# A change to a kernel

A Trainium2 kernel in raw Bass. Each change is traced through the code before it is run; then its result is given, and at the end why.

## The inputs

From the reference program:

~~~python
kernel_name = 'mk_xattn_ffn_d2_seqx_r4_875f87'
~~~

The reference program's inputs, by name, type and shape:

~~~text
x: float32 [8, 256, 256]
ctx_1024: float32 [8, 256, 256]
mask_BxSxS2_bf0: bool [8, 256, 256]
L0_xattn_Wq: float32 [256, 256]
L0_xattn_Wk: float32 [256, 256]
L0_xattn_Wv: float32 [256, 256]
L0_xattn_Wout: float32 [256, 256]
L0_xattn_b_out: float32 [256]
L0_ffn_Wg: float32 [256, 16]
L0_ffn_bg: float32 [16]
L0_ffn_bias: float32 [16]
L0_ffn_W1: float32 [16, 256, 512]
L0_ffn_b1: float32 [16, 512]
L0_ffn_W2: float32 [16, 512, 256]
L0_ffn_b2: float32 [16, 256]
L1_xattn_Wq: float32 [256, 256]
L1_xattn_bq: float32 [256]
L1_xattn_Wk: float32 [256, 256]
L1_xattn_bk: float32 [256]
L1_xattn_Wv: float32 [256, 256]
L1_xattn_bv: float32 [256]
L1_xattn_Wo: float32 [256, 256]
L1_xattn_bo: float32 [256]
L1_ffn_ln_g: float32 [256]
L1_ffn_ln_b: float32 [256]
L1_ffn_Wr: float32 [256, 7]
L1_ffn_W1: float32 [7, 256, 1024]
L1_ffn_W3: float32 [7, 256, 1024]
L1_ffn_W2: float32 [7, 1024, 256]
L1_ffn_W1s: float32 [256, 1024]
L1_ffn_W3s: float32 [256, 1024]
L1_ffn_W2s: float32 [1024, 256]
~~~

## The kernel

This version passes the check below. Parts that the changes do not touch are left out, as marked.

~~~python
from contextlib import ExitStack, contextmanager
import numpy as np
import concourse.bass as bass
from concourse import mybir
F32 = mybir.dt.float32
F32R = mybir.dt.float32r
BF16 = mybir.dt.bfloat16
I32 = mybir.dt.int32
U32 = mybir.dt.uint32
U8 = mybir.dt.uint8
ALU = mybir.AluOpType
ACT = mybir.ActivationFunctionType
AX = mybir.AxisListType
P = 128
B, S, D = 8, 256, 256
T = B * S
NT = T // P
TPB = S // P
DC = D // P
H = 16
DK = D // H
HPC = P // DK
LN_EPS = 1e-5
# ... lines 24 to 26 left out
KS = len(STACK_Q) * DK
G = 4
# ... lines 29 to 31 left out
MASKED = -1e30
# ... lines 33 to 39 left out
E1, F1, CAP = 7, 1024, 732
FC1 = F1 // P
W1C = 2 * DC * P + D
XT = -(-CAP // P)
# ... lines 44 to 46 left out
OUT_OF_RANGE = 1e6
@contextmanager
def signals(nc, resting):
    mine = []
    def signal(name):
        mine.append(nc.alloc_semaphore(name=name))
        return mine[-1]
    yield signal
    nc.clear_and_free_semaphores(mine)
    again = [nc.alloc_semaphore(name=s.name + "_rest", num=s.num) for s in mine]
    while resting:
        nc.release_semaphore(resting.pop())
    resting += again
def alloc(nc, ctx):
    def sb(name, shape, dt=F32):
        return ctx.enter_context(nc.sbuf_tensor(name, shape, dt))
    m = {"resting": []}
    m["xres"] = sb("xres", [P, NT, D])
    m["mv"] = sb("mv", [P, NT, 2])
    m["rstd"] = sb("rstd", [P, NT])
    m["ident"] = sb("ident", [P, P])
    m["identb"] = sb("identb", [P, P], BF16)
    m["ones"] = sb("ones", [P, P], BF16)
    m["before"] = sb("before", [P, P], BF16)
    m["minus"] = sb("minus", [P, G, S], BF16)
    m["gate"] = sb("gate", [P, 2, NT])
    m["slot"] = sb("slot", [P, 2, NT], U32)
    m["slot_back"] = sb("slot_back", [P, 2, NT], U32)
# ... lines 75 to 80 left out
LAST_ROWS = slice((B - 1) * TPB, NT)
# ... lines 82 to 93 left out
def load_stack(eng, stack, j, parts_dram, w, n, loaded, only=range(PARTS)):
# ... lines 95 to 97 left out
        src = parts_dram[w, bass.ds(n, 1), part].rearrange("n c (d h) s -> d (n c) (h s)", h=HPC)
# ... lines 99 to 112 left out
        last = act.activation(kv["vals"][:, f * TPB:(f + 1) * TPB], src.rearrange("p (t h d) -> p t h d", t=TPB, h=H), ACT.Copy)
# ... lines 114 to 116 left out
def free(u):
    return u + 1
def ready(u, n=0):
    return u + 1 + n
def attend_block(nc, m, a, layer, W, parts_dram, vals, fill, ctxT, x=None, masks=None, ye=None, constants=False, ahead=None, router=None):
# ... lines 122 to 124 left out
    kept = ye is not None
    ctx = ExitStack()
    with ctx:
        def sb(name, shape, dt=F32):
            return ctx.enter_context(nc.sbuf_tensor(f"{name}_{layer}", shape, dt))
        signal = ctx.enter_context(signals(nc, m["resting"]))
        def sem(name):
            return signal(f"{name}_{layer}")
        pool_stepped, pool_steps = sem("pool_stepped"), [0]
        measured = sem("measured")
        def sems(name, n=2):
            return [sem(f"{name}{j}") for j in range(n)]
# ... lines 137 to 154 left out
        mv = sb("mv", [P, TPB, 2])
# ... lines 156 to 160 left out
        rstd = sb("rstd", [P, NT])
# ... lines 162 to 164 left out
        hT = sb("hT", [P, 2, DC, S])
# ... lines 166 to 169 left out
            back = sb("back", [P, B, TPB, 2, D])
# ... lines 171 to 177 left out
        ps = ctx.enter_context(nc.psum_tensor(f"att_ps_{layer}", [P, 8, 512], F32))
        SB, TB, OB, MB, XB = 0, 2, 4, 6, 7
# ... lines 180 to 185 left out
        spread_ready, root_ready = sem("spread_ready"), sem("root_ready")
        var_ready, root_made = sem("var_ready"), sem("root_made")
        ident_ready, minus_ready, identb_ready = sem("ident_ready"), sem("minus_ready"), sem("identb_ready")
        h_ready, h_turned, hT_ready = sem("h_ready"), sem("h_turned"), sem("hT_ready")
# ... lines 190 to 198 left out
        o_turned, normed = sem("o_turned"), sem("normed")
# ... lines 200 to 203 left out
        FEED, NORM = 2, 3
# ... lines 205 to 324 left out
                sp.dma_start(m["xres"][:, tiles], x[:, tiles]).then_inc(x_loaded[part], 16)
# ... lines 326 to 396 left out
        def _(pool):
# ... lines 398 to 428 left out
            if constants:
                pool.memset(m["ident"][:], 0.0)
                pool.drain()
                pool.affine_select(out=m["ident"][:], in_=m["ident"][:], compare_op=ALU.not_equal, fill=1.0,
                                   base=0, pattern=[[-1, P]], channel_multiplier=1).then_inc(ident_ready, 1)
                pool.memset(m["minus"][:], 0.0)
                for part in range(2):
                    pool.drain()
                    last = pool.affine_select(out=m["minus"][:], in_=m["minus"][:], compare_op=ALU.not_equal, fill=-1.0,
                                              base=-(KS + part * G), pattern=[[-1, G], [0, S]], channel_multiplier=1)
                last.then_inc(minus_ready, 1)
                pool.tensor_copy(m["identb"][:], m["ident"][:]).then_inc(identb_ready, 1)
            if causal:
                pool.memset(later[:], 0.0)
                pool.drain()
                for t in range(TPB):
                    pool.affine_select(out=later[:, 0, t], in_=later[:, 0, t], compare_op=ALU.is_ge, fill=MASKED,
                                       base=t * P, pattern=[[-1, S]], channel_multiplier=1)
                    last = pool.affine_select(out=later[:, 1, t], in_=later[:, 1, t], compare_op=ALU.is_ge, fill=MASKED,
                                              base=-t * P, pattern=[[1, S]], channel_multiplier=-1)
# ... lines 449 to 451 left out
            if constants:
# ... lines 453 to 455 left out
                pool.affine_select(out=m["before"][:], in_=m["before"][:], compare_op=ALU.is_gt, fill=0.0,
                                   base=0, pattern=[[1, P]], channel_multiplier=-1)
# ... lines 458 to 507 left out
        def _(dve):
# ... lines 509 to 521 left out
            def reduce(at, u):
# ... lines 523 to 534 left out
                src = ps[:, unit_bank(at, u), :].rearrange("p (h k) -> p h k", h=heads)[:, :, 0:keys(qt)]
# ... lines 536 to 569 left out
                moved = dve.tensor_copy(m["mv"][:, bass.ds(n * TPB, TPB), :], mv[:])
# ... lines 571 to 686 left out
        def _(act):
# ... lines 688 to 744 left out
            def batch(n, j, r, first, last):
                for g in range(NG):
# ... lines 747 to 753 left out
                    for x0 in range(G):
                        slot = g * G + x0
# ... lines 756 to 1011 left out
def route_block(nc, m, layer, E, a, hall, router, shared=None, biases=None, rows=None, w2=None, kv=None):
    ctx = ExitStack()
    with ctx:
        def sb(name, shape, dt=F32):
            return ctx.enter_context(nc.sbuf_tensor(f"{name}_r{layer}", shape, dt))
        signal = ctx.enter_context(signals(nc, m["resting"]))
        def sem(name):
            return signal(f"{name}_r{layer}")
        def sems(name, n=2):
            return [sem(f"{name}{j}") for j in range(n)]
        capped = layer == 1
        N2 = 2 * NT
        wr, w_loaded = router["wr"], router["loaded"]
        bias = lng = router["table"]
        hn = sb("hn", [P, B, TPB, D]) if capped else None
        hT = sb("hT", [P, 2, DC, S])
        across = sb("across", [E, B, S])
        logits = sb("logits", [P, NT, E])
        left = sb("left", [P, NT, E])
        fall = sb("fall", [P, E])
        rise = sb("rise", [P, E])
# ... lines 1033 to 1035 left out
        best = sb("best", [P, 2, NT])
        key = sb("key", [P, NT, E])
        keymax = sb("keymax", [P, NT])
        pick = sb("pick", [P, 2, NT, E], BF16)
        counted = sb("counted", [P, E])
        firsts = sb("firsts", [P, E], BF16)
        work = sb("work", [P, N2, E])
# ... lines 1043 to 1047 left out
        base = sb("base", [P, E])
        past = sb("past", [P, NB0, E])
        owner = sb("owner", [P, NB0])
        pos = sb("pos", [P, N2])
        home = sb("home", [P, N2])
        kept = sb("kept", [P, N2])
        slotf = sb("slotf", [P, N2])
        e2 = sb("e2", [P, NT])
        ps = ctx.enter_context(nc.psum_tensor(f"route_ps_{layer}", [P, 8, 512], F32))
        TB, LB, RB, CB, WB = 0, 2, 4, 5, 6
        QUARTERS = 1 if capped else 4
        BQ, TQ = B // QUARTERS, NT // QUARTERS
        const_ready = sem("const_ready")
        var_ready, root_ready = sem("var_ready"), sem("root_ready")
        h_ready, turned, hT_ready = sem("h_ready"), sems("turned"), sems("hT_ready")
        rows_stored = sem("rows_stored")
        logits_made = sems("logits_made")
        across_made, across_ready = sem("across_made"), sem("across_ready")
        gap_ready, gap_exp = sem("gap_ready"), sem("gap_exp")
        logits_taken, picked = sem("logits_taken"), sem("picked")
        totals_made, ranks_made, firsts_ready = sem("totals_made"), sem("ranks_made"), sem("firsts_ready")
# ... lines 1069 to 1074 left out
        def _(sp):
# ... lines 1076 to 1093 left out
            if shared:
                sw, sw_loaded = shared
                sp.dma_start(sw[:], a["W_1"][0].rearrange("f p n -> p f n")).then_inc(sw_loaded, 16)
        @block.gpsimd
        def _(pool):
            def small(out, pattern, base=0, channel=0):
                return pool.iota(out, pattern=pattern, base=base, channel_multiplier=channel,
                                 allow_small_or_imprecise_dtypes=True)
# ... lines 1102 to 1141 left out
        def _(pe):
# ... lines 1143 to 1152 left out
            ranks = ps[:, RB, 0:N2 * E].rearrange("p (c t e) -> p c t e", c=2, t=NT)
            def rank(q):
                pe.wait_ge(picked, q + 1)
                lo, hi = q * TQ, (q + 1) * TQ
                pe.matmul(ranks[:, :, lo:hi], m["before"][:], pick[:, :, lo:hi], start=q == 0, stop=False, skip_group_check=True)
                for t in range(lo, min(hi, NT - 1)):
                    n = NT - 1 - t
                    pe.matmul(ranks[:, :, t + 1:NT], m["ones"][:], pick[:, :, t].unsqueeze(2).to_broadcast([P, 2, n, E]),
                              start=False, stop=False, skip_group_check=True)
# ... lines 1162 to 1212 left out
        def _(dve):
            dve.tensor_scalar(m["rstd"][:, LAST_ROWS], m["mv"][:, LAST_ROWS, 1], LN_EPS, None, ALU.add).then_inc(var_ready, 1)
# ... lines 1215 to 1218 left out
            def norm(n):
                if n == B - 1:
                    dve.wait_ge(root_ready, 1)
                    dve.reciprocal(m["rstd"][:, LAST_ROWS], m["rstd"][:, LAST_ROWS])
                    dve.drain()
                for t in range(TPB):
                    k = n * TPB + t
                    last = dve.tensor_scalar(hn[:, n, t, :] if capped else hall[:, k], m["xres"][:, k], m["mv"][:, k:k + 1, 0], m["rstd"][:, k:k + 1],
                                             ALU.subtract, ALU.mult)
                if capped:
                    dve.drain()
                    dve.tensor_tensor(hn[:, n], hn[:, n], lng[:, 0].unsqueeze(1).to_broadcast([P, TPB, D]), ALU.mult)
                    dve.drain()
                    last = dve.tensor_tensor(hall[:, n * TPB:(n + 1) * TPB], hn[:, n], lng[:, 1].unsqueeze(1).to_broadcast([P, TPB, D]), ALU.add)
                last.then_inc(h_ready, 1)
            def then(ins):
                dve.drain()
            def pick_two(q):
                tiles = slice(q * TQ, (q + 1) * TQ)
                def over_tiles(ap):
                    return ap.unsqueeze(1).to_broadcast([P, TQ, E])
                def over_experts(ap):
                    return ap.unsqueeze(2).to_broadcast([P, TQ, E])
# ... lines 1242 to 1249 left out
                src = logits
                for c in range(2):
# ... lines 1252 to 1258 left out
                    else:
# ... lines 1260 to 1262 left out
                        src = left
                gap = dve.tensor_tensor(e2[:, tiles], best[:, 1, tiles], best[:, 0, tiles], ALU.subtract)
# ... lines 1265 to 1277 left out
            picks = pick[:].rearrange("p c t e -> p (c t) e")
# ... lines 1279 to 1294 left out
            then(dve.tensor_scalar(m["gate"][:, 0], e2[:], 1.0, None, ALU.add))
            then(dve.reciprocal(m["gate"][:, 0], m["gate"][:, 0]))
            then(dve.tensor_tensor(m["gate"][:, 1], m["gate"][:, 0], e2[:], ALU.mult))
            dve.wait_ge(ranks_made, 1)
            ranks = ps[:, RB, 0:N2 * E].rearrange("p (n e) -> p n e", n=N2)
            if capped:
# ... lines 1301 to 1304 left out
                gates = m["gate"][:].rearrange("p c t -> p (c t)")
                then(dve.tensor_tensor(gates, gates, kept[:], ALU.mult))
                then(dve.tensor_tensor(home[:], slotf[:], kept[:], ALU.mult))
                dve.tensor_copy(m["slot_back"][:].rearrange("p c t -> p (c t)"), home[:])
                then(dve.tensor_scalar(kept[:], kept[:], -OUT_OF_RANGE, OUT_OF_RANGE, ALU.mult, ALU.add))
                then(dve.tensor_tensor(slotf[:], slotf[:], kept[:], ALU.add))
                dve.tensor_copy(m["slot"][:].rearrange("p c t -> p (c t)"), slotf[:])
# ... lines 1312 to 1315 left out
                dve.tensor_copy(m["slot_back"][:].rearrange("p c t -> p (c t)"), pos[:])
# ... lines 1317 to 1321 left out
def experts0_block(nc, m, a, rows, ye, b1, b2, b_loaded, w2_sb, w2_loaded, W, ahead, kv, parts_dram):
    ctx = ExitStack()
    with ctx:
        def sb(name, shape, dt=F32):
            return ctx.enter_context(nc.sbuf_tensor(f"{name}_e0", shape, dt))
        signal = ctx.enter_context(signals(nc, m["resting"]))
        def sem(name):
            return signal(f"{name}_e0")
        def sems(name, n):
            return [sem(f"{name}{j}") for j in range(n)]
# ... lines 1332 to 1345 left out
        ps = ctx.enter_context(nc.psum_tensor("e0_ps", [P, 8, 512], F32))
        XB, HB, YB, OB = 0, 2, 4, 6
# ... lines 1348 to 1367 left out
        def _(sp):
# ... lines 1369 to 1376 left out
            loaded = ahead["loaded"]
# ... lines 1378 to 1388 left out
        def _(pool):
            flat = kv["ctx"][:].rearrange("p f c s -> p (f c s)")
            one = DC * S
            left = flat[:, 0:one]
# ... lines 1393 to 1425 left out
        def _(act):
# ... lines 1427 to 1440 left out
            def hide(i, j):
                n = RING * i + j
                e = act.value_load(m["block_expert"][0:1, bass.ds(n, 1)], min_val=0, max_val=E0 - 1)
                act.wait_ge(hid_made, ready(n, MADE))
                act.wait_ge(y_made, free(n) + Y_MADE - 2)
# ... lines 1446 to 1449 left out
            def store(i, j):
                n = RING * i + j
                act.wait_ge(y_ready, ready(n, 2))
# ... lines 1453 to 1466 left out
        def _(dve):
# ... lines 1468 to 1480 left out
            for k in range(0, 2 * NT, MARKS):
                some, t = slice(k, k + MARKS), k % NT
                dve.tensor_tensor(in_block[:, some], m["count"][:, 0:NB0].unsqueeze(1).to_broadcast([P, MARKS, NB0]),
                                  blk[:, some].unsqueeze(2).to_broadcast([P, MARKS, NB0]), ALU.is_equal).then_inc(blocks_marked, 1)
# ... lines 1485 to 1487 left out
                dve.tensor_tensor(tokens[:, some, 1], in_block[:, some],
                                  m["tile_of"][:, t:t + MARKS].unsqueeze(2).to_broadcast([P, MARKS, NB0]), ALU.mult).then_inc(tiles_ready, 1)
# ... lines 1490 to 1492 left out
            dve.scalar_tensor_tensor(out=owner[:], in0=ps[:, OB, NB0:2 * NB0], scalar=float(P), in1=carried[:],
                                     op0=ALU.mult, op1=ALU.add).then_inc(owners_ready, 1)
            dve.wait_ge(b_loaded, 32)
            def take_rows(i, j):
                n = RING * i + j
                dve.wait_ge(turned, ready(n, TURNED))
                dve.wait_ge(hid_made, free(n))
                dve.tensor_copy(xT[:, j % 2].rearrange("p c s -> p (c s)"), ps[:, XB + j % 2, 0:DC * P]).then_inc(xT_ready, 1)
            def take_sums(i, j):
                n = RING * i + j
                e = dve.value_load(m["block_expert"][0:1, bass.ds(n, 1)], min_val=0, max_val=E0 - 1)
                dve.wait_ge(y_made, ready(n, Y_MADE))
                dve.wait_ge(y_stored[j], 16 * (i + 1))
                dve.tensor_tensor(y[:, j], ps[:, YB + j % 2, 0:D], b2[:, bass.ds(e, 1), :].rearrange("p a d -> p (a d)"),
                                  ALU.add).then_inc(y_ready, 1)
# ... lines 1508 to 1518 left out
        def _(pe):
# ... lines 1520 to 1522 left out
            def turn(i, j):
                n = RING * i + j
                pe.wait_ge(x_loaded[j], 16 * (i + 1))
                pe.wait_ge(xT_ready, free(n))
# ... lines 1527 to 1529 left out
            def first(i, j):
                n = RING * i + j
                pe.wait_ge(w_loaded[j], 16 * (i + 1))
                pe.wait_ge(xT_ready, ready(n, 2))
                pe.wait_ge(hid_ready, free(n))
# ... lines 1535 to 1540 left out
            def second(i, j, e):
                n = RING * i + j
                pe.wait_ge(hid_ready, ready(n, 2))
                pe.wait_ge(y_ready, free(n))
# ... lines 1545 to 1573 left out
            turn(0, 0)
            turn(0, 1)
            first(0, 0)
            pe.wait_ge(w2_loaded, 16 * W2_LOADS)
# ... lines 1578 to 1584 stand in the diff
            return ctx.enter_context(nc.sbuf_tensor(f"{name}_e1", shape, dt))
        signal = ctx.enter_context(signals(nc, m["resting"]))
        def sem(name):
            return signal(f"{name}_e1")
        def sems(name, n=2):
            return [sem(f"{name}{j}") for j in range(n)]
        ROUNDS = XT // 2
        UN = 2 * FC1
        w = sb("w", [P, 2, W1C])
        wp = sb("wp", [P, 2, 2, W1C], F32R)
        swp = sb("swp", [P, FC1, 2, W1C], F32R)
        x = sb("x", [P, XT, D])
        staged = sb("staged", [P, DC, XT * P])
        xT = sb("xT", [P, 2, DC, XT * P], F32R)
        act_a = sb("act_a", [P, 2, HALF])
        hid = sb("hid", [P, 2, HALF])
# ... lines 1601 to 1612 stand in the diff
        first_done, silu_ready, mixed = sem("first_done"), sem("silu_ready"), sem("mixed")
        hid_high, hid_cut, second_done = sem("hid_high"), sem("hid_cut"), sem("second_done")
        y_taken = [sem("y_taken_scalar"), sem("y_taken_vector")]
        y_stored, y_free = sem("y_stored"), sem("y_free")
        back_loaded, joined, out_stored = [sems(f"back_loaded{n}_") for n in range(NT // 2)], sem("joined"), sem("out_stored")
        block = ctx.enter_context(nc.Block())
        chunks = a["W_1"].rearrange("e f p n -> (e f) p n")
        SHARED = [range(n * NT // 4, (n + 1) * NT // 4) for n in range(4)]
        FIRST = 2
        class Lot:
            def __init__(self, v, tiles=None):
                self.v, self.tiles = v, tiles
                self.count = XT if tiles is None else len(tiles)
# ... lines 1626 to 1630 left out
        S0, S1 = Lot(0, SHARED[0]), Lot(1, SHARED[1])
        S2, S3 = Lot(AFTER, SHARED[2]), Lot(AFTER + 1, SHARED[3])
        def lots(eng, body):
            body(S0, None, S1, None)
            body(S1, lambda c: c, Lot(FIRST), S0)
            body(Lot(FIRST), lambda c: FC1 + c, Lot(FIRST + 1), S1)
            with eng.Fori(FIRST + 1, AFTER) as v:
                body(Lot(v), lambda c: (v - FIRST + 1) * FC1 + c, Lot(v + 1), Lot(v - 1))
            body(S2, None, S3, Lot(AFTER - 1))
            body(S3, None, None, S2)
        def routed(v, c):
            return (v - FIRST) * FC1 + c
        def weights(lot, c, q):
# ... lines 1644 to 1652 stand in the diff
        def halves(lot, half):
            return slice(lot.first_row[half], lot.first_row[half] + lot.count // 2 * P)
        def staged_by(lot, half):
            return ((half + 1) * (lot.count // 2) - 1) // 2
        @block.sync
        def _(sp):
# ... lines 1659 to 1664 stand in the diff
                             hall[:, t:t + XT // 2]).then_inc(shared_stored, 16)
            def body(lot, row, following, previous):
                v = lot.v
                if lot is S0 or lot in (S2, S3):
                    return
                if lot is S1:
                    load(FIRST, 0, row(FC1))
# ... lines 1672 to 1676 left out
                sp.wait_ge(x_turned, following.round0 + 1)
                sp.dma_start(x[:], xe[bass.ds((v + 1 - FIRST) * CAP, XT * P), :].rearrange("(n p) d -> p n d", p=P)).then_inc(x_loaded, 16)
                if lot is not S1:
                    for c in range(2, FC1 + 1):
# ... lines 1681 to 1683 left out
            last = S3.tiles[0]
            for p in range(last // 2):
                sp.wait_ge(joined, p + 1)
                sp.dma_start(dst[:, 2 * p:2 * p + 2], m["xres"][:, 2 * p:2 * p + 2]).then_inc(out_stored, 16)
            sp.wait_ge(joined, last // 2 + 1)
            sp.dma_start(dst[:, last:NT], m["xres"][:, last:NT]).then_inc(out_stored, 16)
# ... lines 1690 to 1695 stand in the diff
                        pool.wait_ge(slots_filled[t % 2], 16 * ((c * NT + t) // 2))
                    pool.indirect_dma_start(xe, bass.IndirectOffsetOnAxis(ap=m["slot"][:, c, t:t + 1], axis=0),
                                            hall[:, t, :], None, bounds_check=xe.shape[0] - 1,
                                            oob_is_err=False).then_inc(slots_filled[t % 2], 16)
            primed(pool, y_free)
            with pool.Fori(0, E1) as e:
# ... lines 1702 to 1704 left out
                pool.dma_start(ye[bass.ds(e * CAP, full), :].rearrange("(n p) d -> p n d", p=P), y[:, 0:XT - 1]).then_inc(y_stored, 16)
                pool.dma_start(ye[bass.ds(e * CAP + full, LAST), :], y[0:LAST, XT - 1]).then_inc(y_stored, 16)
                pool.wait_ge(y_stored, 32 * (e + 1))
                pool.sem_inc(y_free, 1)
            for t in range(NT):
                for c in range(2):
                    if t:
                        pool.wait_ge(back_loaded[(t - 1) // 2][c], 16 * ((t - 1) % 2 + 1))
                    pool.indirect_dma_start(back[:, t, c], None, ye,
                                            bass.IndirectOffsetOnAxis(ap=m["slot_back"][:, c, t:t + 1], axis=0)).then_inc(back_loaded[t // 2][c], 16)
        @block.scalar
# ... lines 1716 to 1727 stand in the diff
                act.activation(xT[:, 0, :, halves(lot, half)], staged[:, :, halves(lot, half)], ACT.Copy).then_inc(x_high, 1)
            def take_y(lot, bank):
                act.wait_ge(second_done, ready(lot.v * UN + UN - 2 + bank, 4))
                last = act.activation(y[:, 2 * bank:2 * bank + 2].rearrange("p n d -> p (n d)"), ps[:, YB + bank], ACT.Copy)
                if bank == 1:
                    last.then_inc(y_taken[0], 1)
            rows_high(S0, 0)
            rows_high(S0, 1)
            def body(lot, row, following, previous):
                v = lot.v
                for u in range(UN):
                    k, n = v * UN + u, lot.rows[u % 2]
                    act.wait_ge(first_done, ready(k, 1))
                    act.wait_ge(mixed, free(k))
                    act.activation(act_a[:, u % 2, 0:n], ps[:, AB + u % 2, 0:n], ACT.Silu).then_inc(silu_ready, 1)
                    act.wait_ge(mixed, ready(k, 2))
                    act.wait_ge(second_done, k + 3)
# ... lines 1745 to 1750 stand in the diff
                        shared_high(u // 2 + 1)
                    elif u == UN - 2 and lot is S1:
                        weights_high(FIRST, 0)
                    elif u % 2 == 0 and not lot.tiles:
                        weights_high(v, u // 2 + 1)
                    if following:
                        if u == UN - 1:
                            rows_high(following, 1)
                if lot.tiles:
                    act.sem_inc(y_taken[0], 1)
                else:
                    act.wait_ge(y_free, before(v - FIRST))
                    take_y(lot, 0)
            lots(act, body)
        @block.vector
        def _(dve):
            lead(dve, w_cut, 2)
# ... lines 1768 to 1773 stand in the diff
            def weights_rest(v, c):
                dve.wait_ge(w_high, ready(routed(v, c)))
# ... lines 1776 to 1781 stand in the diff
                dve.drain()
                dve.wait_ge(x_high, ready(lot.v * 2 + half))
                rows = halves(lot, half)
                dve.tensor_tensor(xT[:, 1, :, rows], staged[:, :, rows], xT[:, 0, :, rows].bitcast(F32), ALU.subtract).then_inc(x_cut, 1)
            def shared_joins(lot, lo, hi):
                xt = m["xres"][:, lot.tiles[lo]:lot.tiles[lo] + hi - lo].rearrange("p n d -> p (n d)")
                return dve.tensor_tensor(xt, xt, ps[:, YB + lo // 2:YB + hi // 2].rearrange("p b f -> p (b f)"), ALU.add)
            def routed_join(tiles):
                for c in range(2):
                    for t in tiles:
                        xt = m["xres"][:, t]
                        dve.scalar_tensor_tensor(out=xt, in0=back[:, t, c], scalar=m["gate"][:, c, t:t + 1], in1=xt, op0=ALU.mult, op1=ALU.add)
                    if c == 0:
                        dve.drain()
            def finish(lot):
                v = lot.v
                if lot.tiles:
                    dve.drain()
                    dve.wait_ge(second_done, ready(v * UN + UN - 2, 4))
                    shared_joins(lot, 0, 2)
                    dve.wait_ge(second_done, ready(v * UN + UN - 1, 4))
                    shared_joins(lot, 2, lot.count).then_inc(y_taken[1], 1)
                else:
                    dve.wait_ge(second_done, ready(v * UN + UN - 1, 4))
# ... lines 1806 to 1817 stand in the diff
                    k, n = v * UN + u, lot.rows[u % 2]
                    dve.drain()
                    dve.wait_ge(silu_ready, ready(k))
                    dve.tensor_tensor(hid[:, u % 2, 0:n], act_a[:, u % 2, 0:n], ps[:, BB + u % 2, 0:n], ALU.mult).then_inc(mixed, 1)
                    dve.wait_ge(hid_high, ready(k))
                    dve.tensor_tensor(hidp[:, u % 2, 1, 0:n], hid[:, u % 2, 0:n], hidp[:, u % 2, 0, 0:n].bitcast(F32),
# ... lines 1824 to 1829 stand in the diff
                        shared_rest(u // 2 + 1)
                    elif u == UN - 2 and lot is S1:
                        weights_rest(FIRST, 0)
                    elif u % 2 == 0 and not lot.tiles:
                        weights_rest(v, u // 2 + 1)
                    if following:
                        if turns(lot, u, following) is not None:
                            stage(following, turns(lot, u, following))
                        if u == UN - 1:
                            rows_rest(following, 1)
                    else:
                        if u % 2:
                            for loaded in back_loaded[u // 2]:
                                dve.wait_ge(loaded, 32)
                            routed_join((u - 1, u))
                            if u < lot.tiles[0]:
# ... lines 1846 to 1853 left out
        @block.tensor
        def _(pe):
            lead(pe, x_turned, 1)
            lead(pe, first_done, 1)
# ... lines 1858 to 1863 stand in the diff
                    if r == 0:
                        pe.wait_ge(x_loaded, 16 * (lot.v - FIRST + 1))
                pe.wait_ge(x_staged, free(lot.round0 + r))
                for c in range(DC):
                    for t in range(2):
                        last = pe.transpose(ps[:, XB, (2 * c + t) * P:(2 * c + t + 1) * P], src[:, 2 * r + t, c * P:(c + 1) * P], m["ident"][:])
                last.then_inc(x_turned, 1)
            def first(lot, u):
                v, c, half = lot.v, u // 2, u % 2
                t0, n = lot.first_row[half], lot.rows[half]
                if half == 0 and lot is S0:
                    pe.wait_ge(sw_cut, ready(c))
                elif half == 0 and not lot.tiles:
                    pe.wait_ge(w_cut, ready(routed(v, c), 2))
                if c == 0:
                    pe.wait_ge(x_cut, ready(v * 2 + half))
                pe.wait_ge(mixed, free(v * UN + u))
# ... lines 1881 to 1886 left out
            def second(lot, u):
                v, c, half = lot.v, u // 2, u % 2
                pe.wait_ge(hid_cut, ready(v * UN + u))
                if u == 0:
                    for taken in y_taken:
                        pe.wait_ge(taken, before(v))
                for t in range(lot.count // 2):
                    tile = half * (lot.count // 2) + t
                    rows = min(P, lot.rows[half] - t * P)
                    out = ps[0:rows, YB + tile // 2, tile % 2 * D:(tile % 2 + 1) * D]
                    for q, (pw, px) in enumerate(PASSES):
                        last = pe.matmul(out, hidp[:, u % 2, px, t * P:t * P + rows], weights(lot, c, pw)[:, 2 * DC * P:],
# ... lines 1899 to 1906 stand in the diff
                    if u:
# ... lines 1908 to 1913 stand in the diff
                    second(lot, UN - 1)
            lots(pe, body)
def two_layers(nc, a, out):
    with ExitStack() as ctx:
        m = alloc(nc, ctx)
        rows0 = nc.dram_tensor("rows0", (T, D), F32, kind="Internal").ap()
        xe1 = nc.dram_tensor("rows1", (ROWS1, D), F32, kind="Internal").ap()
        ye0 = nc.dram_tensor("done0", (ROWS0, D), F32, kind="Internal").ap()
        ye1 = nc.dram_tensor("done1", (E1 * CAP, D), F32, kind="Internal").ap()
        W = [{n: a[f"{n}_{layer}"] for n in ("Wq", "Wk", "Wv", "Wo", "bq", "bk", "bv", "bo") if f"{n}_{layer}" in a} for layer in range(2)]
        parts = [nc.dram_tensor(f"parts_{layer}", (2, B, PARTS, DC, P, S), BF16, kind="Internal").ap() for layer in range(2)]
        def router_of(layer, E, matrix, names, width):
            wr = ctx.enter_context(nc.sbuf_tensor(f"wr_{layer}", [P, DC, E], F32))
            table = ctx.enter_context(nc.sbuf_tensor(f"router_table_{layer}", [P, 2, width], F32))
            signal = ctx.enter_context(signals(nc, m["resting"]))
            return {"wr": wr, "table": table, "rows": [table[:, x, :] for x in range(2)], "matrix": matrix, "names": names,
                    "loaded": signal(f"router_loaded_{layer}")}
        routers = [router_of(0, E0, "Wg", ("bg", "bias"), E0), router_of(1, E1, "Wr", ("ln_g", "ln_b"), D)]
        with nc.sbuf_tensor("vals_0", [P, NT, H, DK], F32) as vals:
            attend_block(nc, m, a, 0, W[0], parts[0], vals, (xe1,), a["ctxT"], x=a["x"], masks=a["masks"], constants=True, router=routers[0])
        with ExitStack() as layer, signals(nc, m["resting"]) as signal:
            def sb(scope, name, shape, dt=F32):
                return scope.enter_context(nc.sbuf_tensor(f"{name}_ahead", shape, dt))
            ahead = {"loaded": signal("ahead_loaded"), "count": 16 * 7}
# ... lines 1938 to 1940 left out
            vals = layer.enter_context(nc.sbuf_tensor("vals_1", [P, NT, H, DK], F32))
            with ExitStack() as experts, signals(nc, m["resting"]) as signal:
                kv = {"wk": ahead["wk"], "wv": ahead["wv"], "bias": ahead["bias"], "W": W[1], "vals": vals,
                      "ctx": sb(experts, "ctx", [P, B - OPENED, DC, S]), "keys": sb(experts, "keys", [P, B - OPENED, DC, S])}
                b_loaded, w2_loaded = signal("b_loaded"), signal("w2_loaded")
                w2 = sb(experts, "w2", [P, E0, FC0 * D])
                b1, b2 = sb(experts, "b1", [P, E0, FC0]), sb(experts, "b2", [P, E0, D])
                with nc.sbuf_tensor("hall_0", [P, NT, D], F32) as hall:
                    route_block(nc, m, 0, E0, a, hall, routers[0], biases=(b1, b2, b_loaded), rows=rows0, w2=(w2, w2_loaded), kv=kv)
# ... lines 1950 to 1959 stand in the diff
    def by_channel(w):
        return w.reshape(*w.shape[:-1], DC, HPC, DK).swapaxes(-1, -2).reshape(w.shape)
    a = {
        "x": i["x"].reshape(NT, P, D).transpose(1, 0, 2),
# ... lines 1964 to 1990 left out
~~~

## The check

Each version is built for the chip and then run in the instruction-level simulator with its race detector on. The run must end, and the outputs must be finite and agree with the reference within bounds. A version can fail by a data race, a semaphore race, a deadlock, NaN or inf, wrong values, a read of memory that it has not written, or a refusal by the build. The simulator fills memory that was never written with NaN and refuses most reads of bytes that still belong to an earlier tile.

## Change 1, to the kernel above

~~~diff
--- before.py
+++ after.py
@@ -1578,7 +1578,7 @@
             with pe.Fori(0, ROUNDS) as i:
                 round_of(i, RING + 2)
             round_of(ROUNDS, LEFT)
-def experts1_block(nc, m, a, hall, xe, ye, out, sw, sw_loaded):
+def experts1_block(nc, m, a, hall, xe, ye, out, router):
     ctx = ExitStack()
     with ctx:
         def sb(name, shape, dt=F32):
@@ -1601,12 +1601,30 @@
         hidp = sb("hidp", [P, 2, 2, HALF], F32R)
         y = sb("y", [P, XT, D])
         back = sb("back", [P, NT, 2, D])
+        sw = back[:].rearrange("p n c d -> p (n c d)")[:, 0:FC1 * W1C].rearrange("p (f n) -> p f n", n=W1C)
+        E, N2 = E1, 2 * NT
+        normed = sb("normed", [P, 2, TPB, D])
+        hT = sb("hT", [P, 2, DC, S])
+        logits, left, key = (sb(name, [P, NT, E]) for name in ("logits", "left", "key"))
+        fall, rise = sb("fall", [P, E]), sb("rise", [P, E])
+        best, keymax, gap = sb("best", [P, 2, NT]), sb("keymax", [P, NT]), sb("gap", [P, NT])
+        pick = sb("pick", [P, 2, NT, E], BF16)
+        counted, firsts = sb("counted", [P, E]), sb("firsts", [P, E], BF16)
+        work = sb("work", [P, N2, E])
+        pos, home, kept, slotf, away = (sb(name, [P, N2]) for name in ("pos", "home", "kept", "slotf", "away"))
         ps = ctx.enter_context(nc.psum_tensor("e1_ps", [P, 8, 512], F32))
-        AB, BB, YB, XB = 0, 2, 4, 7
+        AB, BB, YB, RB, XB = 0, 2, 4, 6, 7
+        made_logits = ps[:, RB, 0:NT * E].rearrange("p (t e) -> p t e", t=NT)
+        ranks = ps[:, RB, P:P + N2 * E].rearrange("p (c t e) -> p c t e", c=2, t=NT)
         assert XT == 6
         w_loaded = sems("w_loaded")
         w_high, w_cut = sem("w_high"), sem("w_cut")
-        sw_high, sw_cut = sem("sw_high"), sem("sw_cut")
+        sw_loaded, sw_high, sw_cut = sems("sw_loaded", FC1), sem("sw_high"), sem("sw_cut")
+        const_ready, var_ready, root_ready = sem("const_ready"), sem("var_ready"), sem("root_ready")
+        h_ready, h_turned, hT_ready = sem("h_ready"), sem("h_turned"), sem("hT_ready")
+        first_logits, logits_made, picked = sem("first_logits"), sem("logits_made"), sem("picked")
+        firsts_ready, ranks_made, slots_ready = sem("firsts_ready"), sem("ranks_made"), sem("slots_ready")
+        gap_ready, gap_exp = sem("gap_ready"), sem("gap_exp")
         shared_stored, slots_filled = sem("shared_stored"), sems("slots_filled")
         x_loaded, x_turned, x_staged = sem("x_loaded"), sem("x_turned"), sem("x_staged")
         x_high, x_cut = sem("x_high"), sem("x_cut")
@@ -1644,9 +1662,11 @@
             return swp[:, c, q] if lot.tiles else wp[:, c % 2, q]
         TURN_AT = {UN // 2 - 2: 0, UN // 2: 1, UN // 2 + 2: 2}
         TURN_LATE = {UN - 5: 0, UN - 4: 1, UN - 3: 2}
+        TURN_SOON = {5: 0, 6: 1}
+        LATER = range(NT // 2 // TPB, B)
         assert len(TURN_AT) == len(TURN_LATE) == ROUNDS
         def turns(lot, u, following):
-            r = (TURN_LATE if lot is S1 else TURN_AT).get(u)
+            r = (TURN_LATE if lot is S1 else TURN_SOON if lot is S0 else TURN_AT).get(u)
             return r if following and r in rounds_of(following) else None
         def rounds_of(lot):
             return range(lot.count // 2)
@@ -1659,6 +1679,9 @@
             def load(v, c, row):
                 sp.wait_ge(w_cut, free(routed(v, c)))
                 sp.dma_start(w[:, c % 2], chunks[bass.ds(row, 1)].rearrange("a p n -> p (a n)")).then_inc(w_loaded[c % 2], 16)
+            for c in range(FC1):
+                sp.dma_start(sw[:, c], a["W_1"][0, c]).then_inc(sw_loaded[c], 16)
+            sp.wait_ge(h_ready, B)
             for half in range(2):
                 t, row = S2.tiles[0] + half * S2.count // 2, E1 * CAP + S2.first_row[half]
                 sp.dma_start(xe[row:row + XT // 2 * P, :].rearrange("(n p) d -> p n d", p=P),
@@ -1690,6 +1713,9 @@
             sp.wait_ge(out_stored, 16 * (last // 2 + 1))
         @block.gpsimd
         def _(pool):
+            pool.iota(fall[:], pattern=[[-1, E]], base=E, channel_multiplier=0, allow_small_or_imprecise_dtypes=True)
+            pool.iota(rise[:], pattern=[[1, E]], base=0, channel_multiplier=0, allow_small_or_imprecise_dtypes=True).then_inc(const_ready, 1)
+            pool.wait_ge(slots_ready, 1)
             for c in range(2):
                 for t in range(NT):
                     if c * NT + t >= 2:
@@ -1716,12 +1742,22 @@
         def _(act):
             primed(act, y_taken[0])
             def shared_high(c):
+                act.wait_ge(sw_loaded[c], 16)
                 act.activation(swp[:, c, 0], sw[:, c], ACT.Copy).then_inc(sw_high, 1)
             def weights_high(v, c):
                 act.wait_ge(w_loaded[c % 2], 16 * ((v - FIRST) * (FC1 // 2) + c // 2 + 1))
                 act.wait_ge(second_done, (v * FC1 + c) * 2 + 2)
                 act.activation(wp[:, c % 2, 0], w[:, c % 2], ACT.Copy).then_inc(w_high, 1)
-            act.wait_ge(sw_loaded, 16)
+            def routing(u):
+                if 1 <= u <= len(LATER):
+                    i = u - 1
+                    act.wait_ge(h_turned, i + 1)
+                    act.activation(hT[:, i % 2].rearrange("p c s -> p (c s)"), ps[:, XB, :], ACT.Copy).then_inc(hT_ready, 1)
+                if u == UN - 3:
+                    act.wait_ge(gap_ready, 1)
+                    act.activation(gap[:], gap[:], ACT.Exp).then_inc(gap_exp, 1)
+            act.wait_ge(var_ready, 1)
+            act.activation(m["rstd"][:, LAST_ROWS], m["rstd"][:, LAST_ROWS], ACT.Sqrt).then_inc(root_ready, 1)
             shared_high(0)
             def rows_high(lot, half):
                 act.wait_ge(x_staged, ready(lot.round0 + staged_by(lot, half), 1))
@@ -1745,6 +1781,8 @@
                     act.activation(hidp[:, u % 2, 0, 0:n], hid[:, u % 2, 0:n], ACT.Copy).then_inc(hid_high, 1)
                     if u == 0 and previous and not previous.tiles:
                         take_y(previous, 1)
+                    if lot is S0:
+                        routing(u)
                     if following and u == UN - 2:
                         rows_high(following, 0)
                     if u % 2 == 0 and lot is S0 and u // 2 + 1 < FC1:
@@ -1768,6 +1806,74 @@
             lead(dve, mixed, 2)
             lead(dve, x_staged, 1)
             primed(dve, y_taken[1])
+            def then(ins):
+                dve.drain()
+            def norm(n):
+                if n == B - 1:
+                    dve.wait_ge(root_ready, 1)
+                    then(dve.reciprocal(m["rstd"][:, LAST_ROWS], m["rstd"][:, LAST_ROWS]))
+                for t in range(TPB):
+                    k = n * TPB + t
+                    dve.scalar_tensor_tensor(out=normed[:, n % 2, t], in0=m["xres"][:, k], scalar=m["mv"][:, k:k + 1, 0],
+                                             in1=router["table"][:, 0], op0=ALU.subtract, op1=ALU.mult)
+                dve.drain()
+                for t in range(TPB):
+                    k = n * TPB + t
+                    last = dve.scalar_tensor_tensor(out=hall[:, k], in0=normed[:, n % 2, t], scalar=m["rstd"][:, k:k + 1],
+                                                    in1=router["table"][:, 1], op0=ALU.mult, op1=ALU.add)
+                last.then_inc(h_ready, 1)
+            def over_tiles(ap):
+                return ap.unsqueeze(1).to_broadcast([P, NT, E])
+            def over_experts(ap):
+                return ap.unsqueeze(2).to_broadcast([P, NT, E])
+            def mark(c, src):
+                then(dve.tensor_reduce(best[:, c], src[:], AX.X, ALU.max))
+                then(dve.tensor_tensor(key[:], src[:], over_experts(best[:, c]), ALU.is_equal))
+            def choose(c):
+                then(dve.tensor_tensor(key[:], key[:], over_tiles(fall[:]), ALU.mult))
+                then(dve.tensor_reduce(keymax[:], key[:], AX.X, ALU.max))
+                return dve.tensor_tensor(pick[:, c], over_tiles(fall[:]), over_experts(keymax[:]), ALU.is_equal)
+            picks = pick[:].rearrange("p c t e -> p (c t) e")
+            gates = m["gate"][:].rearrange("p c t -> p (c t)")
+            def routing(u):
+                if u < len(LATER):
+                    norm(LATER[u])
+                elif u == 8:
+                    dve.wait_ge(logits_made, 1)
+                    dve.wait_ge(const_ready, 1)
+                    then(dve.tensor_copy(logits[:], made_logits))
+                    mark(0, logits)
+                elif u == 9:
+                    then(choose(0))
+                    then(dve.scalar_tensor_tensor(out=left[:], in0=pick[:, 0], scalar=MASKED, in1=logits[:], op0=ALU.mult, op1=ALU.add))
+                elif u == 10:
+                    mark(1, left)
+                    choose(1).then_inc(picked, 1)
+                    dve.tensor_tensor(gap[:], best[:, 1], best[:, 0], ALU.subtract).then_inc(gap_ready, 1)
+                elif u == 11:
+                    then(dve.tensor_reduce(counted[:], pick[:, 0].rearrange("p t e -> p e t"), AX.X, ALU.add))
+                    dve.tensor_copy(firsts[:], counted[:]).then_inc(firsts_ready, 1)
+                    then(dve.tensor_tensor(work[:], rise[:].unsqueeze(1).to_broadcast([P, N2, E]), picks, ALU.mult))
+                    then(dve.tensor_reduce(home[:], work[:], AX.X, ALU.add))
+                elif u == 12:
+                    dve.wait_ge(ranks_made, 1)
+                    then(dve.tensor_tensor(work[:], ranks.rearrange("p c t e -> p (c t) e"), picks, ALU.mult))
+                    then(dve.tensor_reduce(pos[:], work[:], AX.X, ALU.add))
+                    then(dve.tensor_scalar(kept[:], pos[:], float(CAP), None, ALU.is_lt))
+                    dve.scalar_tensor_tensor(out=slotf[:], in0=home[:], scalar=float(CAP), in1=pos[:], op0=ALU.mult, op1=ALU.add)
+                    then(dve.tensor_scalar(away[:], kept[:], -OUT_OF_RANGE, OUT_OF_RANGE, ALU.mult, ALU.add))
+                    then(dve.tensor_tensor(away[:], slotf[:], away[:], ALU.add))
+                    dve.tensor_copy(m["slot"][:].rearrange("p c t -> p (c t)"), away[:]).then_inc(slots_ready, 1)
+                elif u == 13:
+                    then(dve.tensor_tensor(home[:], slotf[:], kept[:], ALU.mult))
+                    dve.tensor_copy(m["slot_back"][:].rearrange("p c t -> p (c t)"), home[:])
+                elif u == 14:
+                    dve.wait_ge(gap_exp, 1)
+                    then(dve.tensor_scalar(m["gate"][:, 0], gap[:], 1.0, None, ALU.add))
+                    then(dve.reciprocal(m["gate"][:, 0], m["gate"][:, 0]))
+                    then(dve.tensor_tensor(m["gate"][:, 1], m["gate"][:, 0], gap[:], ALU.mult))
+                elif u == 15:
+                    dve.tensor_tensor(gates, gates, kept[:], ALU.mult)
             def shared_rest(c):
                 dve.wait_ge(sw_high, ready(c))
                 dve.tensor_tensor(swp[:, c, 1], sw[:, c], swp[:, c, 0].bitcast(F32), ALU.subtract).then_inc(sw_cut, 1)
@@ -1776,6 +1882,8 @@
                 dve.tensor_tensor(wp[:, c % 2, 1], w[:, c % 2], wp[:, c % 2, 0].bitcast(F32), ALU.subtract).then_inc(w_cut, 1)
             def stage(lot, r):
                 dve.wait_ge(x_turned, ready(lot.round0 + r, 1))
+                if lot is S1:
+                    dve.wait_ge(first_logits, 1)
                 at = lot.first_row[r] if lot.tiles else r * 2 * P
                 dve.tensor_copy(staged[:, :, at:at + 2 * P], ps[:, XB, :].rearrange("p (c t) -> p c t", c=DC)).then_inc(x_staged, 1)
             def rows_rest(lot, half):
@@ -1806,12 +1914,18 @@
                     dve.wait_ge(y_free, before(v - FIRST))
                     dve.tensor_copy(y[:, XT - 2], ps[:, YB + 2, 0:D])
                     dve.tensor_copy(y[0:LAST, XT - 1], ps[0:LAST, YB + 2, D:2 * D]).then_inc(y_taken[1], 1)
+            dve.tensor_scalar(m["rstd"][:, LAST_ROWS], m["mv"][:, LAST_ROWS, 1], LN_EPS, None, ALU.add).then_inc(var_ready, 1)
+            dve.wait_ge(router["loaded"], 16 * 3)
+            norm(0)
+            norm(1)
             for r in rounds_of(S0):
                 stage(S0, r)
                 if r == staged_by(S0, 0):
                     shared_rest(0)
                     rows_rest(S0, 0)
             rows_rest(S0, 1)
+            for n in range(2, LATER[0]):
+                norm(n)
             def body(lot, row, following, previous):
                 v = lot.v
                 for u in range(UN):
@@ -1824,6 +1938,8 @@
                                       ALU.subtract).then_inc(hid_cut, 1)
                     if u == 0 and previous:
                         finish(previous)
+                    if lot is S0:
+                        routing(u)
                     if following and u == UN - 2:
                         rows_rest(following, 0)
                     if u % 2 == 0 and lot is S0 and u // 2 + 1 < FC1:
@@ -1858,6 +1974,8 @@
             lead(pe, second_done, 4)
             def turn(lot, r):
                 if lot in (S0, S1, S3):
+                    if lot is S1:
+                        pe.wait_ge(h_ready, lot.tiles[2 * r] // TPB + 1)
                     src = hall[:, lot.tiles[0]:lot.tiles[0] + lot.count]
                 else:
                     src = x
@@ -1899,8 +2017,55 @@
                                          start=c == 0 and q == 0 and tile % 2 == 0, stop=c == FC1 - 1 and q == len(PASSES) - 1,
                                          skip_group_check=True)
                 last.then_inc(second_done, 1)
+            def turn_later(i):
+                n = LATER[i]
+                pe.wait_ge(h_ready, n + 1)
+                if i:
+                    pe.wait_ge(hT_ready, i)
+                else:
+                    pe.wait_ge(x_staged, free(S1.round0))
+                for t in range(TPB):
+                    for c in range(DC):
+                        last = pe.transpose(ps[:, XB, c * S + t * P:c * S + (t + 1) * P], hall[:, n * TPB + t, c * P:(c + 1) * P], m["ident"][:])
+                last.then_inc(h_turned, 1)
+            def logits_of(k, rows):
+                for c in range(DC):
+                    last = pe.matmul(ps[:, RB, k * E:(k + 1) * E], rows[:, c], router["wr"][:, c, :], start=c == 0, stop=c == DC - 1)
+                return last
+            def logits_of_lot(lot):
+                pe.wait_ge(x_staged, ready(lot.round0 + len(rounds_of(lot)) - 1, 1))
+                for i, k in enumerate(lot.tiles):
+                    at = lot.first_row[i // 2] + i % 2 * P
+                    last = logits_of(k, staged[:, :, at:at + P])
+                return last
+            def logits_of_later(i):
+                pe.wait_ge(hT_ready, i + 1)
+                for t in range(TPB):
+                    logits_of(LATER[i] * TPB + t, hT[:, i % 2, :, t * P:(t + 1) * P])
+            def rank():
+                pe.wait_ge(picked, 1)
+                pe.matmul(ranks, m["before"][:], pick[:], start=True, stop=False, skip_group_check=True)
+                for t in range(NT - 1):
+                    n = NT - 1 - t
+                    pe.matmul(ranks[:, :, t + 1:NT], m["ones"][:], pick[:, :, t].unsqueeze(2).to_broadcast([P, 2, n, E]),
+                              start=False, stop=False, skip_group_check=True)
+                pe.wait_ge(firsts_ready, 1)
+                pe.matmul(ranks[:, 1], m["ones"][:], firsts[:].unsqueeze(1).to_broadcast([P, NT, E]),
+                          start=False, stop=True, skip_group_check=True).then_inc(ranks_made, 1)
+            def routing(u):
+                if 2 <= u <= len(LATER) + 1:
+                    logits_of_later(u - 2)
+                if 1 <= u <= len(LATER):
+                    turn_later(u - 1)
+                if u == 7:
+                    logits_of_lot(S1).then_inc(logits_made, 1)
+                if u == 12:
+                    rank()
+            pe.wait_ge(router["loaded"], 16 * 3)
             for r in rounds_of(S0):
+                pe.wait_ge(h_ready, S0.tiles[2 * r] // TPB + 1)
                 turn(S0, r)
+            logits_of_lot(S0).then_inc(first_logits, 1)
             def body(lot, row, following, previous):
                 for u in range(UN):
                     first(lot, u)
@@ -1908,6 +2073,8 @@
                         second(lot, u - 1)
                     elif previous:
                         second(previous, UN - 1)
+                    if lot is S0:
+                        routing(u)
                     if turns(lot, u, following) is not None:
                         turn(following, turns(lot, u, following))
                 if not following:
@@ -1950,10 +2117,7 @@
                 experts0_block(nc, m, a, rows0, ye0, b1, b2, b_loaded, w2, w2_loaded, W[1], ahead, kv, parts[1])
             attend_block(nc, m, a, 1, W[1], parts[1], vals, (), a["ctxT"], ye=ye0, ahead=ahead, router=routers[1])
         with nc.sbuf_tensor("hall_1", [P, NT, D], F32) as hall:
-            with nc.sbuf_tensor("sw", [P, FC1, W1C], F32) as sw, signals(nc, m["resting"]) as signal:
-                sw_loaded = signal("sw_loaded")
-                route_block(nc, m, 1, E1, a, hall, routers[1], shared=(sw, sw_loaded))
-                experts1_block(nc, m, a, hall, xe1, ye1, out, sw, sw_loaded)
+            experts1_block(nc, m, a, hall, xe1, ye1, out, routers[1])
 def lay_out(i):
     c = np.ascontiguousarray
     masks = np.stack([i["mask_BxSxS2_bf0"], i["mask_BxSxS2_bf0"].transpose(0, 2, 1)])
~~~

### Trace

1. The diff in order.
 - Signature: `sw, sw_loaded` are replaced by `router`.
 - Buffers: `sw` becomes a view of `back`. Routing tiles `normed`, `hT`, `logits` and the rest are added.
 - PSUM: `RB` is bank 6. There are new semaphores, and `sw_loaded` becomes eight.
 - Turns: `TURN_SOON`, and `LATER` = range(4, 8).
 - SP: eight `sw` loads and a wait on `h_ready`.
 - Pool: two iotas and a wait on `slots_ready`.
 - ACT: Sqrt, the copies into `hT`, and Exp.
 - DVE: `norm`, `routing`, and a `first_logits` wait in `stage`.
 - PE: transposes, logits and `rank`.
 - Caller: `route_block` for layer 1 is gone.

2. Sizes. NT=16, FC1=8, UN=16, W1C=2*2*128+256=768. `sw` needs 8*768=6144 floats, and `back` holds 16*2*256=8192, so the view fits. The new tiles come to about 12 KiB per partition, while the separate 24 KiB `sw` is gone. The listed e1 tiles make about 140 KiB. With `xres` and `hall` (32 KiB) and the smaller ones the total stays near 190 KiB, well under 208 KiB.

3. Can a gather into `back` overwrite `sw` while it is read? The last reads are `shared_high(7)` and `shared_rest(7)` at u=12 of S0. The pool gathers follow `pool.wait_ge(y_stored, 32 * (e + 1))` for all seven experts. Those stores carry `y` that ACT and DVE produced after S0, through `y_taken`. The pool's wait on it is in left-out lines, but the data dependence of `y` needs it. Each load has its own semaphore, and ACT waits `sw_loaded[c], 16`. DVE reads behind `sw_high`. Ordered.

4. Bank 6 is also `YB + 2`. Does an expert output land there during routing? `second` uses `YB + tile // 2`. S0 and S1 have four tiles, hence banks 4 and 5. Lot FIRST, with six tiles, reaches bank 6 in S1's successor. DVE's last read of RB is at u=12 of S0, and `second` at FIRST waits for `hid_cut` from much later DVE work. The overlap in space is separated in time.

5. Contents of RB. Logits take columns 0..111 and ranks 128..351, inside 512. Each logits group is two matmuls, start then stop, run one after the other. The Trainium skill's PSUM page says `first_mm` clears bits over the bank and not data, so finished logits survive later starts. `rank` has one start, and its later matmuls accumulate with start=False; no other group is open. It waits for `picked`, which DVE sends after copying `made_logits` at u=8. DVE reads ranks only after `ranks_made`. No bank collision.

6. Prologue. DVE increments `var_ready`, waits for 48 on the router, then runs norm(0) and norm(1), so h_ready=2. PE turn(S0,0) needs tiles[0]//2+1=1 and turn(S0,1) needs 2. DVE stages each, and x_staged goes 1, 2, 3. `logits_of_lot(S0)` waits ready(1,1)=3, which is met, then increments `first_logits`. DVE's norm(2) and norm(3) give h_ready=4. ACT waits `var_ready` first, which is DVE's first new instruction, so no cycle. Is 48 the right count? The loads are in left-out lines, but the router names one matrix and two table rows, which makes three DMAs.

7. XB in S0, by trips.
 - u=0: DVE norm(4), h_ready=5.
 - u=1: PE turn_later(0) waits h_ready 5 and x_staged free(2)=3, so both S0 stages are read out. ACT waits h_turned 1, copies, and hT_ready=1.
 - u=2: PE logits_of_later(0) waits hT_ready 1, then turn_later(1) waits 1.
 - u=4: logits_of_later(2), then turn_later(3), which needs h_ready 8. DVE gave it at u=3, after `root_ready`.
 - u=5: logits_of_later(3) waits hT_ready 4, and only then turn(S1,0) writes XB. Its own `x_staged` wait (3) is already satisfied, so this preceding wait is what protects XB.
 - u=6: turn(S1,1) waits x_staged 4, after DVE's stage at u=5.
 - u=7: logits_of_lot(S1) waits ready(3,1)=5, reached at DVE u=6.
 The bank is never rewritten while a reader is pending.

8. `hT` slot reuse: ACT writes slot 0 for i=2 after h_turned 3. PE issued logits_of_later(0) at u=2, before turn_later(2) at u=3. The skill's TensorE page says matmuls complete in program order, so the increment also covers those reads.

9. Does the cross-engine order deadlock? ACT at u needs first(u) and second_done k+3, that is second(u-2), both issued before PE's routing(u). PE routing(u) needs DVE routing(u-1) and ACT routing(u-1). DVE at u=8 waits for PE u=7. PE at u=12 waits for DVE u=10 and 11, and DVE at 12 waits for PE 12 after `hid_cut`. ACT at 13 waits for gap from DVE 10, and DVE at 14 waits for ACT 13. Every wait points back, or sideways to work placed ahead of it. SP's wait for h_ready 8 completes at u=3, and the weight load for lot FIRST that SP issues in S1's body comes afterwards.

10. `staged` reuse. S1 staging overwrites S0 rows that PE read for logits, and `dve.wait_ge(first_logits, 1)` closes that. ACT's readers of S0 rows precede `x_high`, on which `rows_rest` waited. Staging of FIRST waits for x_turned, whose transposes come after logits_of_lot(S1) on PE.

11. DVE hazards.
 - `norm` drains between its two passes. `normed` has two slots, with a drain in every norm between uses.
 - u=10 leaves pick[1] undrained, but `dve.drain()` opens body u=11.
 - At u=12 `slotf` is undrained until the `away` instruction's drain, and is read only afterwards.
 - `gates` at u=15 follows drains at u=14.
 - `home` is read by `slotf` before its rewrite at u=13.

12. Values. LayerNorm is (x-mean)*g*rstd+b, algebraically the old form. Logits: lhsT has features on partitions and 128 tokens, giving [128,7]. Column order c*256+t*128 matches both the `(c t)` and `c s` views. Tiles 0-3, 8-15 and 4-7 cover all 16. Ranks use before within a tile, ones over earlier tiles, and the first-choice total for c=1. The slot is home*CAP+pos, and dropped entries gain 1e6. For `slot_back` the product with `kept` makes them 0, with a zeroed gate. The bf16 tile counts are at most 16, exact.

13. Operand rules. PSUM appears at most once per DVE instruction, and Pool touches no PSUM. All tiles start at partition 0. Pool scatters wait for `slots_ready`, which follows every `hall` write on DVE. `slot_back` at u=13 precedes later `y_taken` and so the gathers.

14. Weighing. No fault was found. The riskiest new access is PE's turn(S1,0) into XB, closed by `pe.wait_ge(hT_ready, i + 1)` in logits_of_later(3) just ahead of it. Residual doubt lies in the left-out parts, such as the router load count and `Lot` rows. The forecast is that this version should pass.

Verdict before the run: it passes the check (chance of passing: 83 in 100).

### Result

The version passed the check.

## Why change 1 passed

A near version failed with a data race:

~~~text
RaceCondition: Single-core race (core 0)
WRITE(normed_e1) without proper synchronization with prior op READ(normed_e1) which is DVE instruction #1390, but this WRITE is only synchronized with DVE instructions through #1389.
Prior Instruction I-10466 : DVE TensorScalarPtr out=[dt.float32@hall_1_set:[[4096, 128], [1, 256]]] in=[dt.float32@normed_e1_set:[[512, 128], [1, 256]], dt.float32@rstd_set:[[16, 128], [1, 1]], dt.float32@router_table_1_set+256:[[512, 128], [1, 256]]] op0=AluOpType.mult reverse0=False op1=AluOpType.add reverse1=False apply_transpose=False is_tensor_scalar_addr=False is_scalar_tensor_tensor=True is_tensor_tensor_scan=False negate_second_output=False 
[cut]
~~~

From that version to this one:

~~~diff
--- before.py
+++ after.py
@@ -1604,5 +1604,5 @@
         sw = back[:].rearrange("p n c d -> p (n c d)")[:, 0:FC1 * W1C].rearrange("p (f n) -> p f n", n=W1C)
         E, N2 = E1, 2 * NT
-        normed = sb("normed", [P, TPB, D])
+        normed = sb("normed", [P, 2, TPB, D])
         hT = sb("hT", [P, 2, DC, S])
         logits, left, key = (sb(name, [P, NT, E]) for name in ("logits", "left", "key"))
@@ -1815,10 +1815,10 @@
                 for t in range(TPB):
                     k = n * TPB + t
-                    dve.scalar_tensor_tensor(out=normed[:, t], in0=m["xres"][:, k], scalar=m["mv"][:, k:k + 1, 0],
+                    dve.scalar_tensor_tensor(out=normed[:, n % 2, t], in0=m["xres"][:, k], scalar=m["mv"][:, k:k + 1, 0],
                                              in1=router["table"][:, 0], op0=ALU.subtract, op1=ALU.mult)
                 dve.drain()
                 for t in range(TPB):
                     k = n * TPB + t
-                    last = dve.scalar_tensor_tensor(out=hall[:, k], in0=normed[:, t], scalar=m["rstd"][:, k:k + 1],
+                    last = dve.scalar_tensor_tensor(out=hall[:, k], in0=normed[:, n % 2, t], scalar=m["rstd"][:, k:k + 1],
                                                     in1=router["table"][:, 1], op0=ALU.mult, op1=ALU.add)
                 last.then_inc(h_ready, 1)
~~~

The place nearest to failure is the two-pass `norm`. It writes `normed`, drains, reads it into `hall`, and returns without a drain. `norm(0)` and `norm(1)` stand side by side, as do iterations 2 and 3 of `for n in range(2, LATER[0])`.

With one slot, `norm(1)` wrote `normed[:, t]` straight behind the reads of `norm(0)`. The near version's message names that read. Its `hall_1`, `normed` and `rstd` operands carry no offset, so it is tile 0 of `norm(0)`, DVE #1390, while the write was synchronized only through #1389. The writer is not printed; it is likely the t = 0 write of `norm(1)`.

Now `normed[:, n % 2, t]` sends `norm(1)` to slot 1. Slot 0 is written again in `norm(2)`, after the `dve.drain()` inside `norm(1)`, which stands behind the reads of `norm(0)`. Slot 1 repeats this for 1 and 3, with the drain inside `norm(2)`. From `norm(4)` on, each body's own `dve.drain()` also intervenes.

The deciding rule comes from the message: the checker does not accept Vector program order alone between a read and a following overwrite. The Trainium skill's VectorE page warns of same-engine read-after-write. Whether one slot would harm a chip was not run.

The trace in hindsight. The forecast was right. Step 11 decided it: "`normed` has two slots, with a drain in every norm between uses" is the very protection the near version lacked. It was closed in one line without trips, and step 14 ranked the XB turn as the riskiest access instead. Recounted: `sw` 6144 of 8192 floats, ranks in columns 128 to 351, x_staged 3 then 4 then 5, h_ready 8 at u=3. Steps 3 and 6 rested on left-out lines (the pool's wait in the expert loop, the three router loads), and steps 6 and 7 assume round numbers from the unprinted `Lot` lines. The pass settles these for the simulator only.

To carry over. When a Vector helper fills a scratch tile, drains, reads it and is called back to back, check that the next call's write to the same slot has an explicit drain, or a wait that covers the last read, behind that read; alternating two slots lets the helper's inner drain serve.
